# A change to a kernel

A Trainium2 kernel in raw Bass. Each change is traced through the code before it is run; then its result is given, and at the end why.

## The inputs

From the reference program:

~~~python
kernel_name = 'mk_adj_resnorm_d2_adj_r2_a782b7'
_drawn_inputs = setup_inputs
def setup_inputs(seed: int=0):
    np.random.seed(seed)
    _w = jnp.asarray
    def _rec_inputs():
        import jax
        import jax.numpy as jnp
        _gk = jax.random.key(seed)
        x = -0.0002928 + 1 * jax.random.normal(jax.random.fold_in(_gk, 1), (2048, 512), jnp.float32)
        _a = jax.random.bernoulli(jax.random.fold_in(_gk, 2), 0.00390625, (2048, 2048))
        _af = _a.astype(jnp.float32)
        adj = _af
        return (x, adj)
    x, adj = _rec_inputs()
    def _L0_gnn_setup():
        import jax, jax.numpy as jnp
        import numpy as np
        N = 2048
        D_IN = 512
        H = 16
        DH = D_IN // H
        ALPHA = 0.2
        MASK_VAL = -65500.0
        key = jax.random.key(seed)
        ks = jax.random.split(key, 7)
        x = jax.random.normal(ks[0], (N, D_IN), dtype=jnp.float32)
        adj = jax.random.randint(ks[1], (N, N), 0, 2).astype(jnp.float32)
        s = 1.0 / np.sqrt(D_IN)
        W_seq = jax.random.normal(ks[2], (D_IN, D_IN), dtype=jnp.float32) * s
        a1 = jax.random.normal(ks[3], (DH,), dtype=jnp.float32) / np.sqrt(DH)
        a2 = jax.random.normal(ks[4], (DH,), dtype=jnp.float32) / np.sqrt(DH)
        W_out = jax.random.normal(ks[5], (D_IN, D_IN), dtype=jnp.float32) * s
        b_out = jax.random.normal(ks[6], (D_IN,), dtype=jnp.float32) * 0.01
        return {'x': x, 'adj': adj, 'W_seq': W_seq, 'a1': a1, 'a2': a2, 'W_out': W_out, 'b_out': b_out}
    _L0_gnn_all = _L0_gnn_setup()
    _L0_gnn_in = {k: v for k, v in _L0_gnn_all.items() if k in ('W_seq', 'a1', 'a2', 'W_out', 'b_out')}
    del _L0_gnn_all
    def _L1_gnn_setup():
        import jax, jax.numpy as jnp
        import numpy as np
        N = 4096
        D = 512
        def adjacent_mat(adj):
            adj = adj + jnp.eye(adj.shape[0], dtype=adj.dtype)
            deg = jnp.sum(adj, axis=1)
            dinv = jnp.where(deg > 0, deg ** (-0.5), 0.0).astype(adj.dtype)
            return dinv[:, None] * adj * dinv[None, :]
        key = jax.random.key(seed)
        k1, k2 = jax.random.split(key)
        x = jax.random.normal(k1, (N, D), dtype=jnp.float32)
        Coefficient2 = 1e-08 * jnp.ones((N, N), dtype=jnp.float32)
        A = jax.random.uniform(k2, (N, N), dtype=jnp.float32)
        return {'x': x, 'Coefficient2': Coefficient2, 'A': A}
    _L1_gnn_all = _L1_gnn_setup()
    _L1_gnn_in = {k: v for k, v in _L1_gnn_all.items() if k in ()}
    del _L1_gnn_all
    return {'x': x, 'adj': adj, 'L0_gnn_W_seq': _L0_gnn_in['W_seq'], 'L0_gnn_a1': _L0_gnn_in['a1'], 'L0_gnn_a2': _L0_gnn_in['a2'], 'L0_gnn_W_out': _L0_gnn_in['W_out'], 'L0_gnn_b_out': _L0_gnn_in['b_out']}
def setup_inputs(seed=0):
    import zlib
    import numpy as np
    out = dict(_drawn_inputs(seed))
    spreads = {}
    factors = {}
    for name, (base, spread) in spreads.items():
        noise = np.random.default_rng([zlib.crc32(name.encode()), seed]).standard_normal(out[name].shape)
        drawn = base * np.exp(spread * noise) if base else spread * noise
        out[name] = jnp.asarray(drawn.astype(out[name].dtype))
    for name, factor in factors.items():
        out[name] = (out[name] * factor).astype(out[name].dtype)
    return out
~~~

## The kernel

This version passes the check below. Parts that the changes do not touch are left out, as marked.

~~~python
import concourse.bass as bass
from concourse import mybir
from contextlib import ExitStack
N, D, H = 2048, 512, 16
P = 128
NB = N // P
KB = D // P
DH = D // H
C = DH + 1
CH = 512
IPB = 2
NG = NB // IPB
VC = 2 * C
GC = 2 * VC
NACT = 9
NDVE = NB - NACT
LOW = 2.0 ** 11
VSCALE = 64.0
EPS = 1e-5
ALPHA = 0.2
fp32 = mybir.dt.float32
fp16 = mybir.dt.float16
fp8 = mybir.dt.float8e4
# ... lines 24 to 26 left out
ALU = mybir.AluOpType
ACT = mybir.ActivationFunctionType
AX = mybir.AxisListType
ONE8 = 56.0
def build(nc, x, adj, w_seq, a1, a2, w_out, b_out, out):
    ctx = ExitStack()
    with ctx:
        def sb(name, shape, dt):
            return ctx.enter_context(nc.sbuf_tensor(name, shape, dt))
        def sem(name):
            return ctx.enter_context(nc.semaphore(name))
        K = 1024
        adjT = sb("adjT", [P, NB, N], u8)
        S8 = sb("S8", [P, NB, N], u8)
        big = sb("big", [P, 64 * K], u8)
        seq = sb("seq", [P, NB, H, C], fp32)
        rows = sb("rows", [P, 2, N], fp32)
        vals = sb("vals", [P, 2, NB, 3 * VC], fp16)
        R = sb("R", [P, NB, 2, C], fp32)
        Nm = sb("Nm", [P, NB, C], fp32)
        Wt = sb("Wt", [P, NB, C], fp32)
        bias = sb("bias", [P, D], fp32)
        up = sb("up", [P, NB, H], fp32)
        bcol = sb("bcol", [P, NB, H], fp32)
        negb = sb("negb", [P, NB, H], fp32)
        vv = sb("vv", [P, 2, NB, H], fp32)
# ... lines 53 to 62 left out
        empty = sb("empty", [P, NB], fp32)
        full = sb("full", [P, NB], fp32)
        degp = sb("degp", [P, NB, 4], fp32)
# ... lines 66 to 70 left out
        G8 = big[:, 0:32 * K].rearrange("p (b n) -> p b n", b=NB)
        stage = big[:, 32 * K:48 * K].bitcast(fp32).rearrange("p (s n) -> p s n", s=2)
        adjm = big[:, 48 * K:52 * K].rearrange("p (s n) -> p s n", s=2)
        xs = big[:, 52 * K:56 * K].bitcast(fp32).rearrange("p (s n) -> p s n", s=2)
        xT = big[:, 56 * K:60 * K].bitcast(fp32).rearrange("p (s k n) -> p s k n", s=2, k=KB)
        wab = big[:, 60 * K:60 * K + 512].bitcast(fp32).rearrange("p (k n) -> p k n", k=KB)
        a12 = big[:, 61 * K:61 * K + 256].bitcast(fp32).rearrange("p (s n) -> p s n", s=2)
        W = vals[:, :, :, :].rearrange("p s b c -> p (s b c)")[:, 0:4 * K].bitcast(fp32)\
            .rearrange("p (k n) -> p k n", k=KB)
        wtmp = rows[:, 0, :].rearrange("p (k n) -> p k n", k=KB)
# ... lines 81 to 84 left out
        WO = big[:, 32 * K:40 * K].bitcast(fp32).rearrange("p (k n) -> p k n", k=KB)
# ... lines 86 to 92 left out
        o_sb = vf[:, 2048:3072].rearrange("p (s n) -> p s n", s=2)
        hid = seq[:, :, :, :].rearrange("p b h c -> p b (h c)")[:, :, 0:D]
        x1 = hid
        pb = [ctx.enter_context(nc.psum_tensor(f"pb{k}", [P, CH], fp32)) for k in range(8)]
        a_dram = nc.dram_tensor("a_rows", (H, N), fp32, kind="Internal").ap()
        w_in = sem("w_in")
        bias_in = sem("bias_in")
        x_in = [sem(f"x_in{k}") for k in range(2)]
        adj_in = [sem(f"adj_in{k}") for k in range(2)]
        consts = sem("consts")
        ones_in = sem("ones_in")
        wmul = sem("wmul")
        wab_ok = sem("wab_ok")
        x_turned = sem("x_turned")
        xT_ok = sem("xT_ok")
        seq_mm = sem("seq_mm")
        seq_ok = sem("seq_ok")
        ab_ok = sem("ab_ok")
        g_ok = sem("g_ok")
        g_done = sem("g_done")
        emp = sem("emp")
        adjm_ok = sem("adjm_ok")
        adj_turned = sem("adj_turned")
        adjT_act = sem("adjT_act")
        adjT_dve = sem("adjT_dve")
        s_turned = sem("s_turned")
        s_ok = sem("s_ok")
# ... lines 120 to 122 left out
        prep = sem("prep")
# ... lines 124 to 126 left out
        e_ok = sem("e_ok")
        scal_ok = sem("scal_ok")
        rows_in = [sem(f"rows_in{k}") for k in range(2)]
# ... lines 130 to 167 left out
        x_v = x.rearrange("(b p) n -> b p n", p=P)
        out_v = out.rearrange("(b p) n -> b p n", p=P)
        @block.sync
        def _(sp):
            sp.dma_start(W, w_seq.rearrange("(k p) n -> p k n", p=P)).then_inc(w_in, 16)
            sp.dma_start(a12[:, 0, :], a1.rearrange("(o d) -> o d", o=1).broadcast_to((P, DH))).then_inc(w_in, 16)
            sp.dma_start(a12[:, 1, :], a2.rearrange("(o d) -> o d", o=1).broadcast_to((P, DH))).then_inc(w_in, 16)
            sp.dma_start(bias[:, :], b_out.rearrange("(o d) -> o d", o=1).broadcast_to((P, D))).then_inc(bias_in, 16)
            for b in range(NB):
                if b >= 2:
                    sp.wait_ge(x_turned, b - 1)
                sp.dma_start(xs[:, b % 2, :], x_v[b]).then_inc(x_in[b % 2], 16)
                if b >= 2:
                    sp.wait_ge(g_ok, b - 1)
                    sp.wait_ge(adjm_ok, b - 1)
                sp.dma_start(stage[:, b % 2, :], adj_v[b]).then_inc(adj_in[b % 2], 16)
            sp.wait_ge(arow_ok, 4)
            sp.dma_start(a_dram, arow).then_inc(arow_out, 16)
            sp.wait_ge(arow_out, 16)
            for h in range(2):
                sp.dma_start(rows[:, h, :], a_dram[h:h + 1, :].broadcast_to((P, N))).then_inc(rows_in[h], 16)
            with sp.Fori(0, (H - 2) // 2) as hp:
                for k in range(2):
                    h = hp * 2 + k
                    sp.wait_ge(masked, hp * (2 * NB) + NB * (k + 1))
                    sp.dma_start(rows[:, k, :], a_dram[bass.ds(h + 2, 1), :].broadcast_to((P, N)))\
                      .then_inc(rows_in[k], 16)
            sp.wait_ge(group_done, NG * H)
            sp.dma_start(WO, w_out.rearrange("(k p) n -> p k n", p=P)).then_inc(wo_in, 16)
            sp.wait_ge(group_done, NG * (H + 1))
            for b in range(NB):
                if b >= 2:
                    sp.wait_ge(res_ok, b - 1)
                sp.dma_start(xres[:, b % 2, :], x_v[b]).then_inc(xres_in[b % 2], 16)
            for b in range(NB):
                sp.wait_ge(o_ok, b + 1)
                sp.dma_start(out_v[b], o_sb[:, b % 2, :]).then_inc(out_done[b % 2], 16)
            for k in range(2):
                sp.wait_ge(out_done[k], 16 * NB // 2)
        @block.gpsimd
        def _(pool):
            pool.memset(ident[:, :], 0.0).then_inc(consts, 1)
            pool.memset(cneg1[:, :], -1.0).then_inc(consts, 1)
            for k, value in enumerate((1.0, LOW, -1.0)):
                pool.memset(cfac[:, k:k + 1], value).then_inc(consts, 1)
            pool.memset(chalf[:, :], -0.5).then_inc(consts, 1)
            pool.wait_ge(consts, 1)
            pool.affine_select(out=ident[:, :], in_=ident[:, :], compare_op=ALU.not_equal, fill=1.0,
                               base=0, pattern=[[-1, P]], channel_multiplier=1).then_inc(consts, 1)
            pool.wait_ge(bmax_p, 1)
            pool.partition_all_reduce(bmax[:, :], bmaxp[:, :], P, bass.bass_isa.ReduceOp.max).then_inc(bmax_ok, 1)
            def factor(k, columns):
                return cfac[:, k:k + 1].unsqueeze(1).broadcast_to((P, NB, columns))
            def build(h, before, done):
                pool.wait_ge(group_done, done)
                n = before
                out_slot = vals[:, build.slot, :, :]
                for kind in range(2):
                    c0 = 0 if kind == 0 else 2 * VC
                    if kind == 1:
                        pool.wait_ge(built, n)
                    pool.tensor_tensor(Wt[:, :, :], seq[:, :, bass.ds(h, 1), :],
                                       vv[:, kind, :, bass.ds(h, 1)].broadcast_to((P, NB, C)),
                                       ALU.mult).then_inc(built, 1)
                    pool.wait_ge(built, n + 1)
                    pool.tensor_tensor(out_slot[:, :, c0:c0 + C], Wt[:, :, :], factor(0, C),
                                       ALU.mult).then_inc(built, 1)
                    pool.wait_ge(built, n + 2)
                    pool.tensor_tensor(Wt[:, :, :], Wt[:, :, :], out_slot[:, :, c0:c0 + C],
                                       ALU.subtract).then_inc(built, 1)
                    pool.wait_ge(built, n + 3)
                    pool.tensor_tensor(out_slot[:, :, c0 + C:c0 + VC], Wt[:, :, :], factor(1, C),
                                       ALU.mult).then_inc(built, 1)
                    n = n + 4
                pool.wait_ge(built, n)
                pool.tensor_tensor(out_slot[:, :, VC:2 * VC], out_slot[:, :, 2 * VC:3 * VC], factor(2, VC),
                                   ALU.mult).then_inc(vals_ok, 1)
# ... lines 245 to 278 left out
            for n in range(2 * NB):
                s = n % 4
                pool.wait_ge(mv_ok, n + 1)
                pool.tensor_scalar(rstd[:, s:s + 1], mv[:, s, 1:2], 1.0, EPS, ALU.mult, ALU.add).then_inc(var_ok, 1)
                pool.wait_ge(var_ok, n + 1)
                pool.tensor_tensor(rstd[:, s:s + 1], rstd[:, s:s + 1], chalf[:, 0:1], ALU.pow).then_inc(rstd_ok, 1)
        @block.scalar
        def _(act):
            for b in range(NB):
                act.wait_ge(adj_in[b % 2], 16 * (b // 2 + 1))
                act.activation(G8[:, b, :].bitcast(fp8), stage[:, b % 2, :], ACT.Copy, scale=0.5,
                               accum_out=rsum[:, b:b + 1], saturate=False).then_inc(g_ok, 1)
                act.wait_ge(x_turned, b + 1)
                if b >= 2:
                    act.wait_ge(seq_mm, b - 1)
                act.activation(xT[:, b % 2, :, :], pb[0][:, :].rearrange("p (k n) -> p k n", k=KB),
                               ACT.Copy).then_inc(xT_ok, 1)
                act.wait_ge(seq_mm, b + 1)
                act.activation(seq[:, b, :, 0:DH], pb[1][:, :].rearrange("p (h d) -> p h d", h=H),
                               ACT.Copy).then_inc(seq_ok, 1)
                for c in (0, 2):
                    act.wait_ge(adj_turned, 4 * b + c + 1)
                    act.activation(adjT[:, 4 * c:4 * c + 4, b * P:(b + 1) * P].bitcast(fp8),
                                   pb[4 + c][:, :].rearrange("p (j n) -> p j n", j=4),
                                   ACT.Copy, saturate=False).then_inc(adjT_act, 1)
            for c in range(4):
                act.wait_ge(arow_mm, c + 1)
                act.activation(arow[:, c * CH:(c + 1) * CH], pb[c][0:H, :], ACT.Copy).then_inc(arow_ok, 1)
            act.wait_ge(e_in, 1)
            act.activation(vv[:, 0, :, :], bcol[:, :, :], ACT.Exp).then_inc(e_ok, 1)
            act.activation(vv[:, 1, :, :], bcol[:, :, :], ACT.Exp, scale=ALPHA).then_inc(e_ok, 1)
            act.activation(up[:, :, :], Wt[:, :, 0:H], ACT.Exp, scale=ALPHA - 1.0).then_inc(e_ok, 1)
            def compare(slot, t, h):
                act.activation(masks[:, slot, t, :].bitcast(i8), rows[:, 1 - slot, :], ACT.Sign,
                               bias=negb[:, t, bass.ds(h, 1)], scale=-1.0).then_inc(act_masked, 1)
            def lows(n, g):
                act.wait_ge(group_done, n + (NG + 1))
                act.wait_ge(banks_free, n + 7)
                act.activation(low[:, g % 2], pb[g][:, 0:IPB * GC].rearrange(
                    "p (i k s c) -> p i k s c", i=IPB, k=2, s=2)[:, :, :, 1, :], ACT.Copy,
                    scale=1.0 / LOW).then_inc(low_ok, 1)
            act.wait_ge(s_ok, 4 * NB)
            act.wait_ge(rows_in[0], 16)
            for t in range(NACT):
                compare(1, t, 0)
            def head(h, n, k, next_rows, last):
                if not last:
                    act.wait_ge(rows_in[(k + 1) % 2], next_rows)
                    act.wait_ge(group_done, n + NG)
                for t in range(NACT):
                    if not last:
                        compare(k, t, h + 1)
                    if t >= 1:
                        lows(n + (t - 1), t - 1)
# ... lines 333 to 337 left out
            def turn(b):
                act.wait_ge(h_turned, b + 1)
                if b >= 2:
                    act.wait_ge(o_mm, b - 1)
                act.activation(hT[:, b % 2, :, :], pb[b % 2][:, :].rearrange("p (k n) -> p k n", k=KB),
                               ACT.Copy).then_inc(hT_ok, 1)
            def expo(b):
                act.wait_ge(m_ok, b + 1)
                act.activation(t2[:, b % 2, :], t2[:, b % 2, :], ACT.Exp).then_inc(ex_ok, 1)
            def lowpart(n, dst):
                act.wait_ge(lo32_ok, n + 1)
                act.activation(dst, t3[:, n % 2, :], ACT.Copy, scale=LOW).then_inc(part_ok, 1)
# ... lines 350 to 358 left out
            def lowsum(n):
                act.wait_ge(p2_mm, n + 1)
                if n >= 2:
                    act.wait_ge(p2_sum, n - 1)
                act.activation(t2[:, n % 2, :], pb[2 * (n % 4) + 1][:, :], ACT.Copy, scale=1.0 / LOW)\
                   .then_inc(p2_low, 1)
# ... lines 365 to 370 left out
        def _(dve):
            dve.memset(seq[:, :, :, DH:C], 1.0).then_inc(ones_in, 1)
            dve.wait_ge(consts, 7)
            dve.tensor_copy(ident8[:, :], ident[:, :], saturate=False).then_inc(consts, 1)
            dve.wait_ge(w_in, 48)
            for s in range(2):
                if s:
                    dve.wait_ge(wab_ok, 1)
                dve.tensor_tensor(wtmp.rearrange("p k (h d) -> p (k h) d", d=DH),
                                  W.rearrange("p k (h d) -> p (k h) d", d=DH),
                                  a12[:, s, :].unsqueeze(1).broadcast_to((P, KB * H, DH)),
                                  ALU.mult).then_inc(wmul, 1)
                dve.wait_ge(wmul, s + 1)
                dve.tensor_reduce(wab[:, :, s * H:(s + 1) * H],
                                  wtmp.rearrange("p k (h d) -> p k h d", d=DH),
                                  axis=AX.X, op=ALU.add).then_inc(wab_ok, 1)
            for b in range(NB):
                dve.wait_ge(g_ok, b + 1)
                dve.tensor_scalar(empty[:, b:b + 1], rsum[:, b:b + 1], 0.0, None, ALU.is_equal).then_inc(emp, 1)
                dve.wait_ge(consts, 8)
                dve.scalar_tensor_tensor(G8[:, b, b * P:(b + 1) * P].bitcast(fp8), ident[:, :], 0.5,
                                         G8[:, b, b * P:(b + 1) * P].bitcast(fp8),
                                         ALU.mult, ALU.add, saturate=False).then_inc(g_done, 1)
                dve.wait_ge(emp, b + 1)
                if b >= 2:
                    dve.wait_ge(adj_turned, 4 * (b - 1))
                dve.tensor_scalar(adjm[:, b % 2, :].bitcast(fp8), stage[:, b % 2, :], empty[:, b:b + 1],
                                  None, ALU.add, saturate=False).then_inc(adjm_ok, 1)
                dve.wait_ge(seq_mm, b + 1)
                dve.tensor_copy(up[:, b, :], pb[2][:, 0:H]).then_inc(ab_ok, 1)
                dve.tensor_copy(bcol[:, b, :], pb[2][:, H:2 * H]).then_inc(ab_ok, 1)
                for c in (1, 3):
                    dve.wait_ge(adj_turned, 4 * b + c + 1)
                    dve.tensor_copy(adjT[:, 4 * c:4 * c + 4, b * P:(b + 1) * P].bitcast(fp8),
                                    pb[4 + c][:, :].rearrange("p (j n) -> p j n", j=4),
                                    saturate=False).then_inc(adjT_dve, 1)
            dve.tensor_scalar(full[:, :], empty[:, :], -1.0, 1.0, ALU.mult, ALU.add).then_inc(prep, 1)
            dve.wait_ge(ab_ok, 2 * NB)
            dve.tensor_reduce(bmaxp[:, :], bcol[:, :, :].rearrange("p b h -> p h b"), axis=AX.X,
                              op=ALU.max).then_inc(bmax_p, 1)
            dve.tensor_scalar(negb[:, :, :], bcol[:, :, :], -1.0, None, ALU.mult).then_inc(prep, 1)
            dve.wait_ge(bmax_ok, 1)
            bm = bmax[:, :].unsqueeze(1).broadcast_to((P, NB, H))
            dve.wait_ge(prep, 2)
            dve.tensor_tensor(bcol[:, :, :], bcol[:, :, :], bm, ALU.subtract).then_inc(prep, 1)
            dve.tensor_tensor(Wt[:, :, 0:H], up[:, :, :], bm, ALU.add).then_inc(prep, 1)
            dve.wait_ge(arow_mm, 4)
            dve.wait_ge(prep, 4)
            dve.tensor_scalar(Wt[:, :, 0:H], Wt[:, :, 0:H], 0.0, None, ALU.max).then_inc(e_in, 1)
            dve.wait_ge(e_ok, 3)
            dve.tensor_scalar(vv[:, :, :, :], vv[:, :, :, :], VSCALE, None, ALU.mult).then_inc(scal_ok, 1)
            for b in range(NB):
                for c in range(4):
                    n = 4 * b + c
                    dve.wait_ge(s_turned, n + 1)
                    dve.scalar_tensor_tensor(S8[:, b, c * CH:(c + 1) * CH].bitcast(fp8), pb[4 + c][:, :], 1.0,
                                             G8[:, b, c * CH:(c + 1) * CH].bitcast(fp8), ALU.mult, ALU.add,
                                             accum_out=degp[:, b, c:c + 1], saturate=False).then_inc(s_ok, 1)
            dve.wait_ge(s_ok, 4 * NB)
            dve.tensor_reduce(deg[:, :], degp[:, :, :], axis=AX.X, op=ALU.add).then_inc(deg_r, 1)
            dve.sem_inc(banks_free, 8)
            def own_compare(slot, t, h):
                dve.tensor_scalar(masks[:, slot, t, :], rows[:, 1 - slot, :], negb[:, t, bass.ds(h, 1)],
                                  ONE8, ALU.is_gt, ALU.mult).then_inc(dve_cmp, 1)
            def cut(slot, t):
                m = masks[:, slot, t, :].bitcast(u32)
                dve.tensor_tensor(m, m, adjT[:, t, :].bitcast(u32), ALU.bitwise_and).then_inc(masked, 1)
            def slot_step(slot, s, h, acts, cmps):
                if s < NDVE:
                    own_compare(slot, NACT + s, h)
                dve.wait_ge(act_masked, acts + (s + 1))
                cut(slot, s)
                if s < NDVE:
                    dve.wait_ge(dve_cmp, cmps + (s + 1))
                    cut(slot, NACT + s)
            def take(n, g, head_no):
                if g == 0:
                    dve.wait_ge(r_free, head_no)
                dve.wait_ge(low_ok, n + 1)
                hi = pb[g][:, 0:IPB * GC].rearrange("p (i k s c) -> p i k s c", i=IPB, k=2, s=2)[:, :, :, 0, :]
                dve.tensor_tensor(R[:, IPB * g:IPB * (g + 1), :, :], hi, low[:, g % 2], ALU.add)\
                   .then_inc(banks_free, 1)
            dve.wait_ge(adjT_act, 2 * NB)
            dve.wait_ge(adjT_dve, 2 * NB)
            dve.wait_ge(rows_in[0], 16)
            for s in range(NACT):
                slot_step(1, s, 0, 0, 0)
            def head(h, hn, n, k, next_rows, acts, cmps, last):
                if not last:
                    dve.wait_ge(rows_in[(k + 1) % 2], next_rows)
                    dve.wait_ge(group_done, n + NG)
                for s in range(NACT):
                    if not last:
                        slot_step(k, s, h + 1, acts, cmps)
                    if s >= 1:
                        take(n + (s - 1), s - 1, hn)
            with dve.Fori(0, H // 2 - 1) as hp:
                head(hp * 2, hp * 2 + 1, hp * (2 * NG), 0, hp * 16 + 16,
                     hp * (2 * NACT) + NACT, hp * (2 * NDVE) + NDVE, False)
                head(hp * 2 + 1, hp * 2 + 2, hp * (2 * NG) + NG, 1, hp * 16 + 32,
                     hp * (2 * NACT) + 2 * NACT, hp * (2 * NDVE) + 2 * NDVE, False)
            head(H - 2, H - 1, NG * (H - 2), 0, 16 * (H // 2), NACT * (H - 1), NDVE * (H - 1), False)
            head(H - 1, H, NG * (H - 1), 1, 0, 0, 0, True)
            def lin(b):
                dve.wait_ge(o_mm, b + 1)
                dve.tensor_tensor(t1[:, b % 4, :], pb[2 + b % 2][:, :], bias[:, :], ALU.add).then_inc(t_ok, 1)
                dve.wait_ge(t_ok, b + 1)
                if b >= 2:
                    dve.wait_ge(elu_ok, b - 1)
                dve.tensor_scalar(t2[:, b % 2, :], t1[:, b % 4, :], 0.0, None, ALU.min).then_inc(m_ok, 1)
            def stat(n, src):
                dve.wait_ge(mv_ok, n)
# ... lines 483 to 503 left out
            def norm(b):
                dve.wait_ge(rstd_ok, b + 1)
                dve.tensor_scalar(x1[:, b, :], t1[:, b % 4, :], mv[:, b % 4, 0:1], rstd[:, b % 4:b % 4 + 1],
                                  ALU.subtract, ALU.mult).then_inc(x1_ok, 1)
                dve.wait_ge(x1_ok, b + 1)
                parts(b, x1[:, b, :], dinv[:, b:b + 1], z16[:, b, 0, :])
# ... lines 510 to 519 left out
            def total(n):
                dve.wait_ge(p2_low, n + 1)
                dve.tensor_tensor(t1[:, n % 4, :], pb[2 * (n % 4)][:, :], t2[:, n % 2, :], ALU.add)\
                   .then_inc(p2_sum, 1)
                dve.wait_ge(p2_sum, n + 1)
# ... lines 525 to 534 left out
            for b in range(NB):
                total(NB + b)
                t = t1[:, (NB + b) % 4, :]
                dve.scalar_tensor_tensor(t, t, full[:, b:b + 1], x1[:, b, :], ALU.mult, ALU.add).then_inc(p2_y, 1)
                dve.wait_ge(p2_y, b + 1)
                stat(NB + b, t)
# ... lines 541 to 544 left out
        def _(pe):
            i8m = ident8[:, :]
            pe.sem_inc(group_done, NG)
            pe.wait_ge(consts, 8)
            pe.wait_ge(w_in, 48)
            pe.wait_ge(wab_ok, 2)
            def turn_x(b):
                pe.wait_ge(x_in[b % 2], 16 * (b // 2 + 1))
                if b >= 1:
                    pe.wait_ge(xT_ok, b)
                for k in range(KB):
                    last = pe.transpose(pb[0][:, k * P:(k + 1) * P], xs[:, b % 2, k * P:(k + 1) * P], ident[:, :])
                last.then_inc(x_turned, 1)
            turn_x(0)
            for b in range(NB):
                pe.wait_ge(xT_ok, b + 1)
                if b >= 1:
                    pe.wait_ge(seq_ok, b)
                    pe.wait_ge(ab_ok, 2 * b)
                for k in range(KB):
                    pe.matmul(pb[1][:, :], xT[:, b % 2, k, :], W[:, k, :], start=(k == 0), stop=(k == KB - 1))
                for k in range(KB):
                    last = pe.matmul(pb[2][:, 0:2 * H], xT[:, b % 2, k, :], wab[:, k, :],
                                     start=(k == 0), stop=(k == KB - 1))
                last.then_inc(seq_mm, 1)
                if b + 1 < NB:
                    turn_x(b + 1)
                pe.wait_ge(adjm_ok, b + 1)
                for c in range(4):
                    if b >= 1:
                        pe.wait_ge(adjT_act if c % 2 == 0 else adjT_dve, 2 * (b - 1) + c // 2 + 1)
                    for j in range(4):
                        jb = 4 * c + j
                        last = pe.matmul(pb[4 + c][:, j * P:(j + 1) * P],
                                         adjm[:, b % 2, jb * P:(jb + 1) * P].bitcast(fp8), i8m,
                                         start=(j == 0), stop=(j == 3), skip_group_check=True)
                    last.then_inc(adj_turned, 1)
            pe.wait_ge(seq_ok, NB)
            pe.wait_ge(ab_ok, 2 * NB)
            for c in range(4):
                for j in range(4):
                    last = pe.matmul(pb[c][0:H, j * P:(j + 1) * P], up[:, 4 * c + j, :], ident[:, :],
                                     start=(j == 0), stop=(j == 3), skip_group_check=True)
                last.then_inc(arow_mm, 1)
            pe.wait_ge(g_done, NB)
            pe.wait_ge(adjT_act, 2 * NB)
            pe.wait_ge(adjT_dve, 2 * NB)
            for b in range(NB):
                for c in range(4):
                    n = 4 * b + c
                    if n >= 4:
                        pe.wait_ge(s_ok, n - 3)
                    for j in range(4):
                        last = pe.matmul(pb[4 + c][:, j * P:(j + 1) * P],
                                         G8[:, 4 * c + j, b * P:(b + 1) * P].bitcast(fp8), i8m,
                                         start=(j == 0), stop=(j == 3), skip_group_check=True)
                    last.then_inc(s_turned, 1)
            def gate(bank, k):
                pe.matmul(bank[:, 0:1], vals[:, k, 0, 0:P], vals[:, k, 0, 0:1], start=True, stop=True)
            def head(n, k, hn, tiles):
                slot = 1 - k
                pe.wait_ge(vals_ok, hn)
                pe.wait_ge(masked, tiles)
                for g in range(NG):
                    pe.wait_ge(banks_free, n + (g + 1))
                    gate(pb[g], k)
                    for i in range(IPB):
                        ib = IPB * g + i
                        o = pb[g][:, i * GC:(i + 1) * GC]
                        for jb in range(NB):
                            pe.matmul(o, masks[:, slot, jb, ib * P:(ib + 1) * P].bitcast(fp8),
                                      vals[:, k, jb, 0:GC], start=(jb == 0), stop=False)
                        for jb in range(NB):
                            last = pe.matmul(o[:, VC:GC], adjT[:, jb, ib * P:(ib + 1) * P].bitcast(fp8),
                                             vals[:, k, jb, GC:GC + VC], start=False, stop=(jb == NB - 1))
                    last.then_inc(group_done, 1)
# ... lines 621 to 626 left out
            def turn_h(b):
                if b >= 2:
                    pe.wait_ge(hT_ok, b - 1)
                for k in range(KB):
                    last = pe.transpose(pb[b % 2][:, k * P:(k + 1) * P], hid[:, b, k * P:(k + 1) * P], ident[:, :])
                last.then_inc(h_turned, 1)
# ... lines 633 to 660 left out
_INS = ["x", "adj", "L0_gnn_W_seq", "L0_gnn_a1", "L0_gnn_a2", "L0_gnn_W_out", "L0_gnn_b_out"]
def kernel(**inputs):
# ... lines 663 to 668 left out
    for name in _INS:
        a = _np.ascontiguousarray(inputs[name])
        arrays[f"in_{name}"] = a
        args.append(nc.dram_tensor(f"in_{name}", a.shape, _mybir.dt.from_np(a.dtype), kind="ExternalInput").ap())
    out = nc.dram_tensor("out_0", (N, D), fp32, kind="ExternalOutput").ap()
# ... lines 674 to 677 left out
~~~

## The check

Each version is built for the chip and then run in the instruction-level simulator with its race detector on. The run must end, and the outputs must be finite and agree with the reference within bounds. A version can fail by a data race, a semaphore race, a deadlock, NaN or inf, wrong values, a read of memory that it has not written, or a refusal by the build. The simulator fills memory that was never written with NaN and refuses most reads of bytes that still belong to an earlier tile.

## Change 1, to the kernel above

~~~diff
--- before.py
+++ after.py
@@ -14,6 +14,9 @@
 GC = 2 * VC
 NACT = 9
 NDVE = NB - NACT
+NACT0 = 12
+NDVE0 = NB - NACT0
+SPS = 5
 LOW = 2.0 ** 11
 VSCALE = 64.0
 EPS = 1e-5
@@ -28,6 +31,15 @@
 ACT = mybir.ActivationFunctionType
 AX = mybir.AxisListType
 ONE8 = 56.0
+def s_schedule():
+    waiting, steps = [], []
+    for b in range(NB):
+        waiting += [(r, c) for r in range(b) for c in range(NB // 4)
+                    if max(r, 4 * c + 3) == b - 1]
+        steps.append(waiting[:SPS])
+        waiting = waiting[SPS:]
+    waiting += [(r, c) for r in range(NB) for c in range(NB // 4) if max(r, 4 * c + 3) == NB - 1]
+    return steps, waiting
 def build(nc, x, adj, w_seq, a1, a2, w_out, b_out, out):
     ctx = ExitStack()
     with ctx:
@@ -72,9 +84,9 @@
         stage = big[:, 32 * K:48 * K].bitcast(fp32).rearrange("p (s n) -> p s n", s=2)
         adjm = big[:, 48 * K:52 * K].rearrange("p (s n) -> p s n", s=2)
         xs = big[:, 52 * K:56 * K].bitcast(fp32).rearrange("p (s n) -> p s n", s=2)
-        xT = big[:, 56 * K:60 * K].bitcast(fp32).rearrange("p (s k n) -> p s k n", s=2, k=KB)
-        wab = big[:, 60 * K:60 * K + 512].bitcast(fp32).rearrange("p (k n) -> p k n", k=KB)
-        a12 = big[:, 61 * K:61 * K + 256].bitcast(fp32).rearrange("p (s n) -> p s n", s=2)
+        xT = big[:, 56 * K:62 * K].bitcast(fp32).rearrange("p (s k n) -> p s k n", s=3, k=KB)
+        wab = big[:, 62 * K:62 * K + 512].bitcast(fp32).rearrange("p (k n) -> p k n", k=KB)
+        a12 = big[:, 63 * K:63 * K + 256].bitcast(fp32).rearrange("p (s n) -> p s n", s=2)
         W = vals[:, :, :, :].rearrange("p s b c -> p (s b c)")[:, 0:4 * K].bitcast(fp32)\
             .rearrange("p (k n) -> p k n", k=KB)
         wtmp = rows[:, 0, :].rearrange("p (k n) -> p k n", k=KB)
@@ -93,6 +105,7 @@
         o_sb = vf[:, 2048:3072].rearrange("p (s n) -> p s n", s=2)
         hid = seq[:, :, :, :].rearrange("p b h c -> p b (h c)")[:, :, 0:D]
         x1 = hid
+        s_steps, s_rest = s_schedule()
         pb = [ctx.enter_context(nc.psum_tensor(f"pb{k}", [P, CH], fp32)) for k in range(8)]
         a_dram = nc.dram_tensor("a_rows", (H, N), fp32, kind="Internal").ap()
         w_in = sem("w_in")
@@ -107,6 +120,7 @@
         xT_ok = sem("xT_ok")
         seq_mm = sem("seq_mm")
         seq_ok = sem("seq_ok")
+        ab_mm = sem("ab_mm")
         ab_ok = sem("ab_ok")
         g_ok = sem("g_ok")
         g_done = sem("g_done")
@@ -169,18 +183,20 @@
         out_v = out.rearrange("(b p) n -> b p n", p=P)
         @block.sync
         def _(sp):
+            sp.dma_start(xs[:, 0, :], x_v[0]).then_inc(x_in[0], 16)
             sp.dma_start(W, w_seq.rearrange("(k p) n -> p k n", p=P)).then_inc(w_in, 16)
             sp.dma_start(a12[:, 0, :], a1.rearrange("(o d) -> o d", o=1).broadcast_to((P, DH))).then_inc(w_in, 16)
             sp.dma_start(a12[:, 1, :], a2.rearrange("(o d) -> o d", o=1).broadcast_to((P, DH))).then_inc(w_in, 16)
-            sp.dma_start(bias[:, :], b_out.rearrange("(o d) -> o d", o=1).broadcast_to((P, D))).then_inc(bias_in, 16)
-            for b in range(NB):
-                if b >= 2:
-                    sp.wait_ge(x_turned, b - 1)
-                sp.dma_start(xs[:, b % 2, :], x_v[b]).then_inc(x_in[b % 2], 16)
+            sp.dma_start(xs[:, 1, :], x_v[1]).then_inc(x_in[1], 16)
+            for b in range(NB):
                 if b >= 2:
                     sp.wait_ge(g_ok, b - 1)
                     sp.wait_ge(adjm_ok, b - 1)
                 sp.dma_start(stage[:, b % 2, :], adj_v[b]).then_inc(adj_in[b % 2], 16)
+                if b + 2 < NB:
+                    sp.wait_ge(x_turned, b + 1)
+                    sp.dma_start(xs[:, b % 2, :], x_v[b + 2]).then_inc(x_in[b % 2], 16)
+            sp.dma_start(bias[:, :], b_out.rearrange("(o d) -> o d", o=1).broadcast_to((P, D))).then_inc(bias_in, 16)
             sp.wait_ge(arow_ok, 4)
             sp.dma_start(a_dram, arow).then_inc(arow_out, 16)
             sp.wait_ge(arow_out, 16)
@@ -214,6 +230,13 @@
             pool.wait_ge(consts, 1)
             pool.affine_select(out=ident[:, :], in_=ident[:, :], compare_op=ALU.not_equal, fill=1.0,
                                base=0, pattern=[[-1, P]], channel_multiplier=1).then_inc(consts, 1)
+            for b in range(NB):
+                pool.wait_ge(emp, b + 1)
+                pool.wait_ge(adj_in[b % 2], 16 * (b // 2 + 1))
+                if b >= 2:
+                    pool.wait_ge(adj_turned, 4 * (b - 1))
+                pool.tensor_scalar(adjm[:, b % 2, :], stage[:, b % 2, :], empty[:, b:b + 1], ONE8,
+                                   ALU.add, ALU.mult).then_inc(adjm_ok, 1)
             pool.wait_ge(bmax_p, 1)
             pool.partition_all_reduce(bmax[:, :], bmaxp[:, :], P, bass.bass_isa.ReduceOp.max).then_inc(bmax_ok, 1)
             def factor(k, columns):
@@ -284,26 +307,35 @@
                 pool.tensor_tensor(rstd[:, s:s + 1], rstd[:, s:s + 1], chalf[:, 0:1], ALU.pow).then_inc(rstd_ok, 1)
         @block.scalar
         def _(act):
-            for b in range(NB):
+            def xt_out(b):
+                act.wait_ge(x_turned, b + 1)
+                if b >= 3:
+                    act.wait_ge(ab_mm, b - 2)
+                act.activation(xT[:, b % 3, :, :], pb[0][:, :].rearrange("p (k n) -> p k n", k=KB),
+                               ACT.Copy).then_inc(xT_ok, 1)
+            def adjt_out(b, c):
+                act.wait_ge(adj_turned, 4 * b + c + 1)
+                act.activation(adjT[:, 4 * c:4 * c + 4, b * P:(b + 1) * P].bitcast(fp8),
+                               pb[4 + c % 2][:, :].rearrange("p (j n) -> p j n", j=4),
+                               ACT.Copy, saturate=False).then_inc(adjT_act, 1)
+            xt_out(0)
+            for b in range(NB):
+                if b + 1 < NB:
+                    xt_out(b + 1)
                 act.wait_ge(adj_in[b % 2], 16 * (b // 2 + 1))
                 act.activation(G8[:, b, :].bitcast(fp8), stage[:, b % 2, :], ACT.Copy, scale=0.5,
                                accum_out=rsum[:, b:b + 1], saturate=False).then_inc(g_ok, 1)
-                act.wait_ge(x_turned, b + 1)
-                if b >= 2:
-                    act.wait_ge(seq_mm, b - 1)
-                act.activation(xT[:, b % 2, :, :], pb[0][:, :].rearrange("p (k n) -> p k n", k=KB),
-                               ACT.Copy).then_inc(xT_ok, 1)
+                if b >= 1:
+                    for c in range(3):
+                        adjt_out(b - 1, c)
                 act.wait_ge(seq_mm, b + 1)
-                act.activation(seq[:, b, :, 0:DH], pb[1][:, :].rearrange("p (h d) -> p h d", h=H),
+                act.activation(seq[:, b, :, 0:DH], pb[1 + b % 2][:, :].rearrange("p (h d) -> p h d", h=H),
                                ACT.Copy).then_inc(seq_ok, 1)
-                for c in (0, 2):
-                    act.wait_ge(adj_turned, 4 * b + c + 1)
-                    act.activation(adjT[:, 4 * c:4 * c + 4, b * P:(b + 1) * P].bitcast(fp8),
-                                   pb[4 + c][:, :].rearrange("p (j n) -> p j n", j=4),
-                                   ACT.Copy, saturate=False).then_inc(adjT_act, 1)
             for c in range(4):
                 act.wait_ge(arow_mm, c + 1)
                 act.activation(arow[:, c * CH:(c + 1) * CH], pb[c][0:H, :], ACT.Copy).then_inc(arow_ok, 1)
+            for c in range(3):
+                adjt_out(NB - 1, c)
             act.wait_ge(e_in, 1)
             act.activation(vv[:, 0, :, :], bcol[:, :, :], ACT.Exp).then_inc(e_ok, 1)
             act.activation(vv[:, 1, :, :], bcol[:, :, :], ACT.Exp, scale=ALPHA).then_inc(e_ok, 1)
@@ -317,10 +349,12 @@
                 act.activation(low[:, g % 2], pb[g][:, 0:IPB * GC].rearrange(
                     "p (i k s c) -> p i k s c", i=IPB, k=2, s=2)[:, :, :, 1, :], ACT.Copy,
                     scale=1.0 / LOW).then_inc(low_ok, 1)
+            act.wait_ge(adjm_ok, NB)
+            act.wait_ge(adj_turned, 4 * NB)
+            act.wait_ge(rows_in[0], 16)
+            for t in range(NACT0):
+                compare(1, t, 0)
             act.wait_ge(s_ok, 4 * NB)
-            act.wait_ge(rows_in[0], 16)
-            for t in range(NACT):
-                compare(1, t, 0)
             def head(h, n, k, next_rows, last):
                 if not last:
                     act.wait_ge(rows_in[(k + 1) % 2], next_rows)
@@ -384,31 +418,51 @@
                 dve.tensor_reduce(wab[:, :, s * H:(s + 1) * H],
                                   wtmp.rearrange("p k (h d) -> p k h d", d=DH),
                                   axis=AX.X, op=ALU.add).then_inc(wab_ok, 1)
+            dve.wait_ge(consts, 8)
+            def ab_out(b):
+                dve.wait_ge(ab_mm, b + 1)
+                dve.tensor_copy(up[:, b, :], pb[3][:, 0:H]).then_inc(ab_ok, 1)
+                dve.tensor_copy(bcol[:, b, :], pb[3][:, H:2 * H]).then_inc(ab_ok, 1)
+            def adjt_out(b):
+                dve.wait_ge(adj_turned, 4 * b + 4)
+                dve.tensor_copy(adjT[:, 12:16, b * P:(b + 1) * P].bitcast(fp8),
+                                pb[5][:, :].rearrange("p (j n) -> p j n", j=4),
+                                saturate=False).then_inc(adjT_dve, 1)
+            def s_out(n, r, c, bank):
+                dve.wait_ge(s_turned, n + 1)
+                dve.scalar_tensor_tensor(S8[:, r, c * CH:(c + 1) * CH].bitcast(fp8), bank[:, :], 1.0,
+                                         G8[:, r, c * CH:(c + 1) * CH].bitcast(fp8), ALU.mult, ALU.add,
+                                         accum_out=degp[:, r, c:c + 1], saturate=False).then_inc(s_ok, 1)
+            n = 0
             for b in range(NB):
                 dve.wait_ge(g_ok, b + 1)
                 dve.tensor_scalar(empty[:, b:b + 1], rsum[:, b:b + 1], 0.0, None, ALU.is_equal).then_inc(emp, 1)
-                dve.wait_ge(consts, 8)
                 dve.scalar_tensor_tensor(G8[:, b, b * P:(b + 1) * P].bitcast(fp8), ident[:, :], 0.5,
                                          G8[:, b, b * P:(b + 1) * P].bitcast(fp8),
                                          ALU.mult, ALU.add, saturate=False).then_inc(g_done, 1)
-                dve.wait_ge(emp, b + 1)
-                if b >= 2:
-                    dve.wait_ge(adj_turned, 4 * (b - 1))
-                dve.tensor_scalar(adjm[:, b % 2, :].bitcast(fp8), stage[:, b % 2, :], empty[:, b:b + 1],
-                                  None, ALU.add, saturate=False).then_inc(adjm_ok, 1)
-                dve.wait_ge(seq_mm, b + 1)
-                dve.tensor_copy(up[:, b, :], pb[2][:, 0:H]).then_inc(ab_ok, 1)
-                dve.tensor_copy(bcol[:, b, :], pb[2][:, H:2 * H]).then_inc(ab_ok, 1)
-                for c in (1, 3):
-                    dve.wait_ge(adj_turned, 4 * b + c + 1)
-                    dve.tensor_copy(adjT[:, 4 * c:4 * c + 4, b * P:(b + 1) * P].bitcast(fp8),
-                                    pb[4 + c][:, :].rearrange("p (j n) -> p j n", j=4),
-                                    saturate=False).then_inc(adjT_dve, 1)
-            dve.tensor_scalar(full[:, :], empty[:, :], -1.0, 1.0, ALU.mult, ALU.add).then_inc(prep, 1)
+                todo = list(s_steps[b])
+                for k in range(4):
+                    if todo:
+                        if n == 0:
+                            dve.wait_ge(g_done, NB // 4)
+                        elif b:
+                            dve.wait_ge(g_done, b)
+                        s_out(n, *todo.pop(0), pb[6 + n % 2])
+                        n += 1
+                if b >= 1:
+                    adjt_out(b - 1)
+                    ab_out(b - 1)
+                for r, c in todo:
+                    s_out(n, r, c, pb[6 + n % 2])
+                    n += 1
+            ab_out(NB - 1)
             dve.wait_ge(ab_ok, 2 * NB)
             dve.tensor_reduce(bmaxp[:, :], bcol[:, :, :].rearrange("p b h -> p h b"), axis=AX.X,
                               op=ALU.max).then_inc(bmax_p, 1)
             dve.tensor_scalar(negb[:, :, :], bcol[:, :, :], -1.0, None, ALU.mult).then_inc(prep, 1)
+            dve.wait_ge(emp, NB)
+            dve.tensor_scalar(full[:, :], empty[:, :], -1.0, 1.0, ALU.mult, ALU.add).then_inc(prep, 1)
+            adjt_out(NB - 1)
             dve.wait_ge(bmax_ok, 1)
             bm = bmax[:, :].unsqueeze(1).broadcast_to((P, NB, H))
             dve.wait_ge(prep, 2)
@@ -417,15 +471,13 @@
             dve.wait_ge(arow_mm, 4)
             dve.wait_ge(prep, 4)
             dve.tensor_scalar(Wt[:, :, 0:H], Wt[:, :, 0:H], 0.0, None, ALU.max).then_inc(e_in, 1)
-            dve.wait_ge(e_ok, 3)
-            dve.tensor_scalar(vv[:, :, :, :], vv[:, :, :, :], VSCALE, None, ALU.mult).then_inc(scal_ok, 1)
-            for b in range(NB):
-                for c in range(4):
-                    n = 4 * b + c
-                    dve.wait_ge(s_turned, n + 1)
-                    dve.scalar_tensor_tensor(S8[:, b, c * CH:(c + 1) * CH].bitcast(fp8), pb[4 + c][:, :], 1.0,
-                                             G8[:, b, c * CH:(c + 1) * CH].bitcast(fp8), ALU.mult, ALU.add,
-                                             accum_out=degp[:, b, c:c + 1], saturate=False).then_inc(s_ok, 1)
+            dve.wait_ge(g_done, NB)
+            for m, (r, c) in enumerate(s_rest):
+                if m == 4:
+                    dve.wait_ge(e_ok, 3)
+                    dve.tensor_scalar(vv[:, :, :, :], vv[:, :, :, :], VSCALE, None, ALU.mult).then_inc(scal_ok, 1)
+                s_out(n, r, c, pb[4 + n % 4])
+                n += 1
             dve.wait_ge(s_ok, 4 * NB)
             dve.tensor_reduce(deg[:, :], degp[:, :, :], axis=AX.X, op=ALU.add).then_inc(deg_r, 1)
             dve.sem_inc(banks_free, 8)
@@ -435,14 +487,15 @@
             def cut(slot, t):
                 m = masks[:, slot, t, :].bitcast(u32)
                 dve.tensor_tensor(m, m, adjT[:, t, :].bitcast(u32), ALU.bitwise_and).then_inc(masked, 1)
-            def slot_step(slot, s, h, acts, cmps):
-                if s < NDVE:
-                    own_compare(slot, NACT + s, h)
+            def slot_step(slot, s, h, acts, cmps, nact=NACT):
+                own = s < NB - nact
+                if own:
+                    own_compare(slot, nact + s, h)
                 dve.wait_ge(act_masked, acts + (s + 1))
                 cut(slot, s)
-                if s < NDVE:
+                if own:
                     dve.wait_ge(dve_cmp, cmps + (s + 1))
-                    cut(slot, NACT + s)
+                    cut(slot, nact + s)
             def take(n, g, head_no):
                 if g == 0:
                     dve.wait_ge(r_free, head_no)
@@ -450,11 +503,11 @@
                 hi = pb[g][:, 0:IPB * GC].rearrange("p (i k s c) -> p i k s c", i=IPB, k=2, s=2)[:, :, :, 0, :]
                 dve.tensor_tensor(R[:, IPB * g:IPB * (g + 1), :, :], hi, low[:, g % 2], ALU.add)\
                    .then_inc(banks_free, 1)
-            dve.wait_ge(adjT_act, 2 * NB)
-            dve.wait_ge(adjT_dve, 2 * NB)
+            dve.wait_ge(adjT_act, 3 * NB)
+            dve.wait_ge(adjT_dve, NB)
             dve.wait_ge(rows_in[0], 16)
-            for s in range(NACT):
-                slot_step(1, s, 0, 0, 0)
+            for s in range(NACT0):
+                slot_step(1, s, 0, 0, 0, NACT0)
             def head(h, hn, n, k, next_rows, acts, cmps, last):
                 if not last:
                     dve.wait_ge(rows_in[(k + 1) % 2], next_rows)
@@ -466,10 +519,11 @@
                         take(n + (s - 1), s - 1, hn)
             with dve.Fori(0, H // 2 - 1) as hp:
                 head(hp * 2, hp * 2 + 1, hp * (2 * NG), 0, hp * 16 + 16,
-                     hp * (2 * NACT) + NACT, hp * (2 * NDVE) + NDVE, False)
+                     hp * (2 * NACT) + NACT0, hp * (2 * NDVE) + NDVE0, False)
                 head(hp * 2 + 1, hp * 2 + 2, hp * (2 * NG) + NG, 1, hp * 16 + 32,
-                     hp * (2 * NACT) + 2 * NACT, hp * (2 * NDVE) + 2 * NDVE, False)
-            head(H - 2, H - 1, NG * (H - 2), 0, 16 * (H // 2), NACT * (H - 1), NDVE * (H - 1), False)
+                     hp * (2 * NACT) + (NACT0 + NACT), hp * (2 * NDVE) + (NDVE0 + NDVE), False)
+            head(H - 2, H - 1, NG * (H - 2), 0, 16 * (H // 2), NACT0 + NACT * (H - 2),
+                 NDVE0 + NDVE * (H - 2), False)
             head(H - 1, H, NG * (H - 1), 1, 0, 0, 0, True)
             def lin(b):
                 dve.wait_ge(o_mm, b + 1)
@@ -546,8 +600,6 @@
             i8m = ident8[:, :]
             pe.sem_inc(group_done, NG)
             pe.wait_ge(consts, 8)
-            pe.wait_ge(w_in, 48)
-            pe.wait_ge(wab_ok, 2)
             def turn_x(b):
                 pe.wait_ge(x_in[b % 2], 16 * (b // 2 + 1))
                 if b >= 1:
@@ -555,30 +607,68 @@
                 for k in range(KB):
                     last = pe.transpose(pb[0][:, k * P:(k + 1) * P], xs[:, b % 2, k * P:(k + 1) * P], ident[:, :])
                 last.then_inc(x_turned, 1)
-            turn_x(0)
-            for b in range(NB):
-                pe.wait_ge(xT_ok, b + 1)
+            def ab(b):
+                if b == 0:
+                    pe.wait_ge(wab_ok, 2)
                 if b >= 1:
-                    pe.wait_ge(seq_ok, b)
                     pe.wait_ge(ab_ok, 2 * b)
                 for k in range(KB):
-                    pe.matmul(pb[1][:, :], xT[:, b % 2, k, :], W[:, k, :], start=(k == 0), stop=(k == KB - 1))
-                for k in range(KB):
-                    last = pe.matmul(pb[2][:, 0:2 * H], xT[:, b % 2, k, :], wab[:, k, :],
-                                     start=(k == 0), stop=(k == KB - 1))
-                last.then_inc(seq_mm, 1)
+                    last = pe.matmul(pb[3][:, 0:2 * H], xT[:, b % 3, k, :],
+                                     wab[:, k, :], start=(k == 0), stop=(k == KB - 1))
+                last.then_inc(ab_mm, 1)
+            def turn_adj(b, c):
+                if c == 0:
+                    pe.wait_ge(adjm_ok, b + 1)
+                if c >= 2:
+                    pe.wait_ge(adjT_act, 3 * b + c - 1)
+                elif b >= 1 and c == 0:
+                    pe.wait_ge(adjT_act, 3 * b)
+                elif b >= 1:
+                    pe.wait_ge(adjT_dve, b)
+                for j in range(4):
+                    jb = 4 * c + j
+                    last = pe.matmul(pb[4 + c % 2][:, j * P:(j + 1) * P],
+                                     adjm[:, b % 2, jb * P:(jb + 1) * P].bitcast(fp8), i8m,
+                                     start=(j == 0), stop=(j == 3), skip_group_check=True)
+                last.then_inc(adj_turned, 1)
+            def turn_s(n, r, c, bank, ring):
+                if n >= ring:
+                    pe.wait_ge(s_ok, n - ring + 1)
+                for j in range(4):
+                    last = pe.matmul(bank[:, j * P:(j + 1) * P],
+                                     G8[:, 4 * c + j, r * P:(r + 1) * P].bitcast(fp8), i8m,
+                                     start=(j == 0), stop=(j == 3), skip_group_check=True)
+                last.then_inc(s_turned, 1)
+            turn_x(0)
+            n = 0
+            for b in range(NB):
                 if b + 1 < NB:
                     turn_x(b + 1)
-                pe.wait_ge(adjm_ok, b + 1)
-                for c in range(4):
+                pe.wait_ge(xT_ok, b + 1)
+                if b == 0:
+                    pe.wait_ge(w_in, 48)
+                if b >= 2:
+                    pe.wait_ge(seq_ok, b - 1)
+                todo = list(s_steps[b])
+                if todo:
+                    pe.wait_ge(g_done, b)
+                for k in range(KB):
+                    last = pe.matmul(pb[1 + b % 2][:, :], xT[:, b % 3, k, :], W[:, k, :],
+                                     start=(k == 0), stop=(k == KB - 1))
+                    if k == KB - 1:
+                        last.then_inc(seq_mm, 1)
                     if b >= 1:
-                        pe.wait_ge(adjT_act if c % 2 == 0 else adjT_dve, 2 * (b - 1) + c // 2 + 1)
-                    for j in range(4):
-                        jb = 4 * c + j
-                        last = pe.matmul(pb[4 + c][:, j * P:(j + 1) * P],
-                                         adjm[:, b % 2, jb * P:(jb + 1) * P].bitcast(fp8), i8m,
-                                         start=(j == 0), stop=(j == 3), skip_group_check=True)
-                    last.then_inc(adj_turned, 1)
+                        turn_adj(b - 1, k)
+                    if todo:
+                        turn_s(n, *todo.pop(0), pb[6 + n % 2], 2)
+                        n += 1
+                if b >= 1:
+                    ab(b - 1)
+                for r, c in todo:
+                    turn_s(n, r, c, pb[6 + n % 2], 2)
+                    n += 1
+            ab(NB - 1)
+            pe.wait_ge(xT_ok, NB)
             pe.wait_ge(seq_ok, NB)
             pe.wait_ge(ab_ok, 2 * NB)
             for c in range(4):
@@ -586,19 +676,15 @@
                     last = pe.matmul(pb[c][0:H, j * P:(j + 1) * P], up[:, 4 * c + j, :], ident[:, :],
                                      start=(j == 0), stop=(j == 3), skip_group_check=True)
                 last.then_inc(arow_mm, 1)
+            for c in range(4):
+                turn_adj(NB - 1, c)
             pe.wait_ge(g_done, NB)
-            pe.wait_ge(adjT_act, 2 * NB)
-            pe.wait_ge(adjT_dve, 2 * NB)
-            for b in range(NB):
-                for c in range(4):
-                    n = 4 * b + c
-                    if n >= 4:
-                        pe.wait_ge(s_ok, n - 3)
-                    for j in range(4):
-                        last = pe.matmul(pb[4 + c][:, j * P:(j + 1) * P],
-                                         G8[:, 4 * c + j, b * P:(b + 1) * P].bitcast(fp8), i8m,
-                                         start=(j == 0), stop=(j == 3), skip_group_check=True)
-                    last.then_inc(s_turned, 1)
+            pe.wait_ge(adjT_act, 3 * NB)
+            pe.wait_ge(adjT_dve, NB)
+            first = n
+            for r, c in s_rest:
+                turn_s(n, r, c, pb[4 + n % 4], 2 if n - first < 4 else 4)
+                n += 1
             def gate(bank, k):
                 pe.matmul(bank[:, 0:1], vals[:, k, 0, 0:P], vals[:, k, 0, 0:1], start=True, stop=True)
             def head(n, k, hn, tiles):
~~~

### Trace

1. Hunks in order.
 - Constants: `NACT0 = 12`, `NDVE0 = 4`, `SPS = 5`, and `s_schedule()`, which gives (row block, column chunk) pairs for the G8 transposes.
 - `big`: `xT` gets three slots (56K to 62K), `wab` moves to 62K, `a12` to 63K.
 - New semaphore `ab_mm`.
 - SP: x0 goes first, x is prefetched two blocks ahead, bias goes last.
 - Pool: builds `adjm` as u8.
 - Act: `xt_out` one block ahead; `adjt_out` for c = 0..2 from `pb[4 + c % 2]`; seq from `pb[1 + b % 2]`; 12 first compares before the `s_ok` wait.
 - DVE: `ab_out` from pb[3], `adjt_out` for c = 3 from pb[5], `s_out` from pb[6]/pb[7], later from `pb[4 + n % 4]`; new base counts for `acts` and `cmps`.
 - PE: matching reorder of all of these.

2. Layout of `big`. `xT` needs 3·4·128·4 = 6144 bytes, exactly 56K to 62K. `wab` needs 4·32·4 = 512 bytes, ending at 62.5K. `a12` takes 256 bytes from 63K. None overlap. The left-out alias lines (arow, masks, vf) are not visible.

3. Is `adjm` right when Pool writes u8? `ALU.add, ALU.mult` with `empty` and `ONE8` gives (adj + empty)·56, which is 0 or 56. The byte 56 is 0x38, sign 0, exponent 7, mantissa 0, which is 1.0 in fp8 e4. `own_compare` writes that same byte into the masks. Both operands lie in SBUF, so the Trainium skill's rule that GpSimd cannot touch PSUM is met.

4. Ordering of that write. `empty` comes through `emp` ≥ b+1 and `stage` through `adj_in`. Slot b%2 was last read by `turn_adj(b-2)`, whose last increment makes `adj_turned` 4(b-1), the awaited value. SP overwrites stage after `g_ok` and `adjm_ok` ≥ b-1, covering both readers of block b-2. Closed.

5. x and xT. SP at b loads x(b+2) into `xs[b%2]` after `x_turned` ≥ b+1, so block b has been read. `turn_x(b)` waits `xT_ok` ≥ b, freeing pb[0]. `xt_out(3)` overwrites slot 0 after `ab_mm` ≥ 1, so `ab(0)` is done; seq matmul 0 precedes it on PE. The Trainium skill states that matmuls complete in program order. In general `ab_mm` ≥ b-2 means `ab(b-3)`, the previous user of slot b%3.

6. seq and ab banks. `pb[1 + b % 2]` was last used by b-2; PE waits `seq_ok` ≥ b-1. `ab(b)` waits `ab_ok` ≥ 2b, both copies of block b-1. Block 0 takes `w_in` 48 before W and `wab_ok` 2 before wab. Closed.

7. adj banks, block b: c=0 and c=2 use pb[4], c=1 and c=3 use pb[5]. At c=0, `adjT_act` ≥ 3b means c=2 of b-1 has left pb[4]. At c=1, `adjT_dve` ≥ b means c=3 of b-1 has left pb[5]. At c=2, 3b+1 means c=0 was copied; at c=3, 3b+2 means c=1 was. For b=15: 45, 15, 46, 47. No bank collision.

8. Schedule by hand. b=4 gives (0..3, 0), 4 items; b=5, 6, 7 give 1 each. At b=8, 9 are ready and 5 taken; b=9: 4+2, takes 5; b=10: 1+2, takes 3; b=11: 2. At b=12: 2+12, takes 5, leaves 9; b=13: 12, leaves 7; b=14: 10, leaves 5; b=15: 8, leaves 3. Total 42. The rest is 3 + 3 + 16 = 22, and 42 + 22 = 64, so every degp and S8 tile is written once.

9. Are those tiles' sources complete? A tile at step b has max(r, 4c+3) ≤ b-1. PE waits `g_done` ≥ b before transposing. DVE's first `s_out` falls at b=4 with `g_done` ≥ 4; later trips wait `g_done` ≥ b. DVE's fresh diagonal write is in row b, which no tile of that step reads. For the rest both wait `g_done` ≥ 16.

10. s bank reuse. In the loop `pb[6 + n % 2]`, ring 2, waits `s_ok` ≥ n-1. At the switch n=42: bank 6, last used by n=40, with `s_ok` ≥ 41. n=43: bank 7, used by 41, with ≥ 42. n=44 and 45 use banks 4 and 5, freed by `adjT_act` 48 and `adjT_dve` 16. n=46 returns to bank 6, used by 42, with ≥ 43. DVE picks the same bank by the same n. Closed.

11. Does the interleaving lock up? Trip b=8: DVE does four `s_out`, then `adjt_out(7)`, `ab_out(7)`, then the fifth. PE emits `turn_adj(7,k)` and `turn_s` alternately for k=0..3, then `ab(7)`, then the fifth. `turn_adj(7,1)` needs `adjT_dve` 7, from DVE trip 7. `turn_adj(7,3)` needs Act's first two copies, reached after `xt_out(9)` and G8(8). `xt_out(9)` needs `turn_x(9)`, at the head of PE trip 8, whose x was issued in SP trip 7; it also needs `ab_mm` 7, from PE trip 7. G8(8) needs SP trip 8, which needs Pool block 6, hence DVE trip 6. Every dependency points backwards.

12. Could the first trips or the tail lock? Trip 0: `turn_x(1)` needs x1, issued unconditionally, and `xt_out(0)`; Act then takes `xt_out(1)`, G8(0) and seq 0. Tail: `ab(15)` needs `ab_ok` 30 from DVE trip 15. PE does arow, then `turn_adj(15)`; Act copies arow first, then adj. DVE does bmaxp, negb and full, then `adjt_out(15)`, in a matching order. Pool reaches `bmax_p` after its adjm loop, which needs only `adj_turned` 56 at the end. `e_in` follows, and m=4 waits `e_ok` 3, which Act reaches without any s tile. No cycle.

13. arow banks pb[0..3]: PE waits `xT_ok` 16, `seq_ok` 16 and `ab_ok` 32, so all readers are gone. arow's SBUF place is in a left-out line. Pool's read of stage for block 15 can now coincide with Act writing arow, which matters only if arow lies in stage slot 1. No printed line shows that.

14. Act's early compares write masks slot 1. Slot 0 must not be G8 while it is live. The masks line is left out, but it would need 64K bytes for two slots, the size of `big`, which puts slot 1 at 32K to 64K. Its old users are stage (`adjm_ok` 16, and Act's own G8), adjm (`adj_turned` 64), and xs, xT and wab (earlier PE work). a12 is ordered through `wab_ok` and PE. All precede the compare. If arow were there, `rows_in[0]` follows `arow_out`. Slot 0 is written only after `s_ok` 64, which still precedes `head`.

15. Counts. First head: 12 `act_masked` and 4 `dve_cmp`, 16 `masked`. Head 0 uses bases 12 and 4; head 1 uses 21 and 11; hp=6 starts at 12+108 and 4+84; head 14 uses 12+126 and 4+98. Each equals the increments issued so far. `masked` stays 16 per head, so the SP and PE waits hold.

16. Remaining moves. `full` now waits `emp` 16, and `prep` still reaches 2 before bcol is overwritten and 4 before the max. `vv` scaling still follows `e_ok` 3. The initial `banks_free` follows that wait, hence Act's arow reads. W inside `vals` was last read before arow_mm, which precedes `scal_ok`. Pool's wait on it is in left-out lines. The bias load moves later; `bias_in` is still incremented, and its wait is in a left-out line.

17. Forecast: a pass. The riskiest new access is Act's early write of masks slot 1 over stage, adjm and xs; `act.wait_ge(adjm_ok, NB)` and `act.wait_ge(adj_turned, 4 * NB)` close it. The remaining doubt is the unseen aliases, arow above all.

Verdict before the run: it passes the check (chance of passing: 88 in 100).

### Result

The version passed the check.

## Why change 1 passed

A near version failed with a data race:

~~~text
PsumBankConflict: PSUM bank conflict (core 0): PE WRITE(pb3) and the earlier DVE READ(pb3) both use PSUM bank 3, partitions 0-31, and nothing orders them: the earlier instruction is DVE instruction #13 and engine PE is only synchronized with DVE instructions through #11.
Prior Instruction I-1444 : DVE TensorCopy out=[dt.float32@bcol_set:[[256, 128], [1, 16]]] in=[dt.float32@pb3_set+16:[[512, 128], [1, 16]]]  update:S[ab_ok]++1
[cut]
~~~

From that version to this one:

~~~diff
--- before.py
+++ after.py
@@ -422,6 +422,6 @@
             def ab_out(b):
                 dve.wait_ge(ab_mm, b + 1)
-                dve.tensor_copy(up[:, b, :], pb[3][:, (b % 2) * 2 * H:(b % 2) * 2 * H + H]).then_inc(ab_ok, 1)
-                dve.tensor_copy(bcol[:, b, :], pb[3][:, (b % 2) * 2 * H + H:(b % 2 + 1) * 2 * H]).then_inc(ab_ok, 1)
+                dve.tensor_copy(up[:, b, :], pb[3][:, 0:H]).then_inc(ab_ok, 1)
+                dve.tensor_copy(bcol[:, b, :], pb[3][:, H:2 * H]).then_inc(ab_ok, 1)
             def adjt_out(b):
                 dve.wait_ge(adj_turned, 4 * b + 4)
@@ -611,8 +611,8 @@
                 if b == 0:
                     pe.wait_ge(wab_ok, 2)
-                if b >= 2:
-                    pe.wait_ge(ab_ok, 2 * (b - 1))
+                if b >= 1:
+                    pe.wait_ge(ab_ok, 2 * b)
                 for k in range(KB):
-                    last = pe.matmul(pb[3][:, (b % 2) * 2 * H:(b % 2 + 1) * 2 * H], xT[:, b % 3, k, :],
+                    last = pe.matmul(pb[3][:, 0:2 * H], xT[:, b % 3, k, :],
                                      wab[:, k, :], start=(k == 0), stop=(k == KB - 1))
                 last.then_inc(ab_mm, 1)
~~~

The place closest to breaking is PSUM bank 3, where PE writes the a1/a2 products and DVE copies them out. In `ab(b)` the line `pe.wait_ge(ab_ok, 2 * b)` makes PE wait for both `ab_out(b - 1)` copies. They are the only earlier DVE readers of that bank not already awaited, so no DVE read of pb[3] is still open when the matmul writes.

The near version put alternate blocks in different columns and waited only `ab_ok` ≥ 2 * (b - 1) from b = 2, with no wait at b = 1. Thus a block's matmul could run while the block before it was still being copied. The message shows such a pair: a PE write of pb3 against a DVE TensorCopy into bcol that reads pb3 at +16, an address that belongs to an even block. PE was synchronized with DVE only through #11, and the copy was #13.

The rule comes from the message and the PSUM skill page alike: accesses by two engines are ordered by bank and quadrant, so disjoint columns of one bank do not help. The kernel before the change waited `pe.wait_ge(ab_ok, 2 * b)` before each block's matmuls into pb[2] from b = 1 on; this version keeps that full wait on pb[3].

The trace in hindsight. The forecast was right. Step 6 decides it: it takes `ab_ok` ≥ 2b as "both copies of block b-1", the very wait the near version weakened. The last step names the early mask write as riskiest; the near run shows the bank 3 wait was also a thin place. Steps 2, 13, 14 and 16 rested on left-out lines (arow, masks, the `scal_ok` and `bias_in` waits); step 14 inferred the mask layout from its size. The pass settles those doubts for the simulator's run, not for the chip.

To carry over. When a change gives a PSUM tile a new bank or splits one bank by columns between blocks, check that the writing engine waits for the other engine's last read of that bank in the same partitions, not merely of the same columns.
